# A change to a kernel

A Trainium2 kernel in raw Bass for eight cores. Each change is traced through the code before it is run; then its result is given, and at the end why.

## The inputs

From the reference program:

~~~python
kernel_name = 'mk_sandwich_d1_jaxref_2048_87a14f'
def setup_inputs(seed: int = 0):
    np.random.seed(seed)
    _w = jnp.asarray
    def _L0_attn_setup():
        import jax, jax.numpy as jnp
        import numpy as np
        HIDDEN = 2048
        NUM_HEADS = 16
        HEAD_DIM = HIDDEN // NUM_HEADS
        key = jax.random.key(seed)
        ks = jax.random.split(key, 5)
        B, S = (2, 2048)
        scale = 1.0 / np.sqrt(HIDDEN)
        return {'hidden_states': jax.random.normal(ks[0], (B, S, HIDDEN), dtype=jnp.float32), 'wq': jax.random.normal(ks[1], (HIDDEN, HIDDEN), dtype=jnp.float32) * scale, 'wk': jax.random.normal(ks[2], (HIDDEN, HIDDEN), dtype=jnp.float32) * scale, 'wv': jax.random.normal(ks[3], (HIDDEN, HIDDEN), dtype=jnp.float32) * scale, 'wo': jax.random.normal(ks[4], (HIDDEN, HIDDEN), dtype=jnp.float32) * scale}
    _L0_attn_in = _L0_attn_setup()
    def _L0_ffn_setup():
        import jax, jax.numpy as jnp
        import numpy as np
        def _sparsify_2to4(h):
            B, S, I = h.shape
            g = h.reshape(B, S, I // 4, 4)
            a = jnp.abs(g)
            _, idx = jax.lax.top_k(a, 2)
            pos = jnp.arange(4)
            mask = (pos == idx[..., 0:1]) | (pos == idx[..., 1:2])
            return (g * mask.astype(g.dtype)).reshape(B, S, I)
        key = jax.random.key(seed)
        k1, k2, k3, k4 = jax.random.split(key, 4)
        B, S, H, I = (4, 2048, 2048, 8192)
        x = jax.random.normal(k1, (B, S, H), dtype=jnp.float32)
        w_gate = jax.random.normal(k2, (H, I), dtype=jnp.float32) / np.sqrt(H)
        w_up = jax.random.normal(k3, (H, I), dtype=jnp.float32) / np.sqrt(H)
        w_down = jax.random.normal(k4, (I, H), dtype=jnp.float32) / np.sqrt(I)
        return {'x': x, 'w_gate': w_gate, 'w_up': w_up, 'w_down': w_down}
    _L0_ffn_in = _L0_ffn_setup()
    _d = {
        "L0_attn_hidden_states": _L0_attn_in["hidden_states"],
        "L0_attn_wq": _L0_attn_in["wq"],
        "L0_attn_wk": _L0_attn_in["wk"],
        "L0_attn_wv": _L0_attn_in["wv"],
        "L0_attn_wo": _L0_attn_in["wo"],
        "L0_ffn_w_gate": _L0_ffn_in["w_gate"],
        "L0_ffn_w_up": _L0_ffn_in["w_up"],
        "L0_ffn_w_down": _L0_ffn_in["w_down"],
    }
    _x0 = _d["L0_attn_hidden_states"]
    _d["L0_attn_hidden_states"] = jax.random.normal(jax.random.fold_in(jax.random.key(seed), 1), (16, 2048, 2048), dtype=_x0.dtype)
    del _x0
    return _d
~~~

## The kernel

This version passes the check below. Parts that the changes do not touch are left out, as marked.

~~~python
import math
import numpy as np
import ml_dtypes
from contextlib import ExitStack
import concourse.bass as bass
import concourse.mybir as mybir
from concourse.bass_utils import run_bass_kernel_spmd
F32 = mybir.dt.float32
I32 = mybir.dt.int32
BF16 = mybir.dt.bfloat16
AF = mybir.ActivationFunctionType
ALU = mybir.AluOpType
AX = mybir.AxisListType
NCORES = 8
NB = 2
S = 2048
D = 2048
NT = S // 128
NH = 16
HD = 128
DI = 8192
NIC = DI // 128
NHC = D // 128
NHEAD = NB * NH
NTT = NB * NT
NGRP = NTT // 4
# ... lines 27 to 29 left out
SLOTS = 20
PAIR0 = [0, 2, 6, 12, 20]
UNIT0 = [0, 4, 8, 16, 24]
GROUP_OF = [0] * 2 + [1] * 4 + [2] * 6 + [3] * 8
# ... lines 34 to 44 left out
    j, half = divmod(i, 2)
# ... lines 46 to 60 left out
BURSTS = []
STEP_BURSTS = {}
for _step in range(-1, NHEAD):
    STEP_BURSTS[_step] = len(BURSTS)
    _nh = _step + 1
    if _nh >= NHEAD:
# ... lines 67 to 72 stand in the diff
            BURSTS.append(("q", _nh, _qd))
            BURSTS.append(("k", _nh, _qd))
            for _i in range(4):
                BURSTS.append(("v", _nh // 4, 4 * _qd + _i))
# ... lines 77 to 88 stand in the diff
def pieces_in(step, slot):
    n = 2 * (STEP_BURSTS[step + 1] - STEP_BURSTS[step])
    if n == 48:
# ... lines 92 to 99 stand in the diff
def pieces_before(step, slot):
    return sum(pieces_in(step, s) for s in range(slot))
# ... lines 102 to 105 left out
FIRST_STATS = {4: 0, 8: 1, 12: 2, 16: 3}
FIRST_NORM = {5: 0, 9: 1, 13: 2, 17: 3}
FIRST_ADD = {6: 0, 10: 1, 14: 2, 18: 3}
FIRST_NORM2 = {7: 0, 11: 1, 15: 2, 19: 3}
# ... lines 110 to 116 left out
def build_program():
    nc = bass.Bass("TRN2", target_bir_lowering=False)
    x_in = nc.dram_tensor("x", [NTT, 128, D], F32, kind="ExternalInput").ap()
# ... lines 120 to 127 left out
    c_mask = nc.dram_tensor("c_mask", [128, 128], F32, kind="ExternalInput").ap()
    y_out = nc.dram_tensor("y", [NTT, 128, D], F32, kind="ExternalOutput").ap()
    wq_b = nc.dram_tensor("wq_b", [NH, 128, NHC, 128], BF16, kind="Internal").ap()
    wk_b = nc.dram_tensor("wk_b", [NH, 128, NHC, 128], BF16, kind="Internal").ap()
    wv_b = nc.dram_tensor("wv_b", [4, 128, NHC, 512], BF16, kind="Internal").ap()
    wo_b = nc.dram_tensor("wo_b", [NHC, 128, D], BF16, kind="Internal").ap()
# ... lines 134 to 140 stand in the diff
    base = 16512
    def at(name, shape, dt, off):
        return nc.alloc_sbuf_tensor_at(name, shape, dt, offset=base + off)
    lnT = at("lnT", [128, NHC, S], BF16, 0)
    V = at("V", [128, 2, NT, 512], BF16, 65536)
# ... lines 146 to 148 left out
    P = at("P", [128, 17408], BF16, 147456)
    PTs = at("PTs", [128, 4, 2, 512], BF16, 182272)
    Osb = at("Osb", [128, 2, 512], BF16, 190464)
    xl = at("xl", [128, D], F32, 192512)
    xh = at("xh", [128, D], BF16, 200704)
    xA = at("xA", [128, 4, D], F32, 147456)
    xhA = at("xhA", [128, 2, D], BF16, 182272)
    wo_res = at("wo_res", [128, NHC, D], BF16, 0)
    otq0 = at("otq0", [128, NH, 512], BF16, 98304)
# ... lines 158 to 172 stand in the diff
    zs = at("zs", [128, 4, 8], F32, 205696)
    dm = at("dm", [128, 4, 8], F32, 205824)
# ... lines 175 to 177 left out
    bsA = at("bsA", [128, 4, 6], F32, 206272)
    mvA = at("mvA", [128, 4, 2], F32, 207360)
    rsA = at("rsA", [128, 4], F32, 206432)
    nbA = at("nbA", [128, 4], F32, 206464)
    bsB = at("bsB", [128, 4, 6], F32, 206496)
    mvB = at("mvB", [128, 4, 2], F32, 207392)
    rsB = at("rsB", [128, 4], F32, 206656)
    nbB = at("nbB", [128, 4], F32, 206688)
    bsF = at("bsF", [128, 4, 4, 6], F32, 206720)
    mvF = at("mvF", [128, 4, 2], F32, 207104)
# ... lines 188 to 193 stand in the diff
        return stack.enter_context(nc.psum_tensor(name, shape, dt))
    with ExitStack() as s1:
        SB = [ps(f"SB{i}", [128, 1024], F32, s1) for i in range(2)]
        PR = [ps(f"PR{i}", [128, 512], F32, s1) for i in range(2)]
        PT = ps("PT", [128, 2, 512], BF16, s1)
# ... lines 199 to 204 stand in the diff
        return ctx.enter_context(nc.semaphore(name))
    s_cst = sem("s_cst")
# ... lines 207 to 210 left out
    s_stA = sem("s_stA")
# ... lines 212 to 217 left out
    s_xn = sem("s_xn")
    s_xhs = sem("s_xhs")
    s_tr = [sem(f"s_tr{i}") for i in range(4)]
# ... lines 221 to 230 left out
    s_pr = sem("s_pr")
    s_ev = sem("s_ev")
# ... lines 233 to 238 left out
    s_t = sem("s_t")
    s_te = sem("s_te")
    s_pv = sem("s_pv")
    s_oev = sem("s_oev")
    s_ost = [sem(f"s_ost{i}") for i in range(2)]
    s_wol = [sem(f"s_wol{i}") for i in range(4)]
    s_oq0 = sem("s_oq0")
# ... lines 246 to 270 stand in the diff
        g.dma_start(g_mask[:], c_mask).then_inc(s_cst, 16)
        g.dma_start(g_id[:], c_id).then_inc(s_cst, 16)
# ... lines 273 to 279 left out
        def cast_qk(h, done):
            g.dma_start(wq_b[h], wq_f[h]).then_inc(done, 16)
# ... lines 282 to 297 left out
        for step in range(NHEAD):
# ... lines 299 to 312 left out
            for _ in range(2 if step < 14 else 4):
                if gu_done < NIC:
                    cast_gu()
                elif wd_done < NIC // 2:
# ... lines 317 to 353 stand in the diff
        for t in range(NT):
            if t >= 4:
                sp.wait_ge(s_nA, t - 3)
            sp.dma_start(xA[:, t % 4, :], x_in[t]).then_inc(s_xA[t % 4], 16)
        def x1_load(t):
            if t > 0:
# ... lines 360 to 369 stand in the diff
            sp.wait_ge(s_oev, u + 1)
            sp.dma_start(ot_s[4 * b + grp, :, h, :], Osb[:, u % 2, :]).then_inc(s_ost[u % 2], 16)
        def lnT_quarter(q):
# ... lines 373 to 381 stand in the diff
                sp.wait_ge(s_cwo, 64)
            sp.dma_start(wo_res[:, :, oq * 512:(oq + 1) * 512],
                         wo_b[:, :, oq * 512:(oq + 1) * 512].rearrange(
                             "c p f -> p c f")).then_inc(s_wol[oq], 16)
        def x0_load(tt):
            if tt > 0:
                sp.wait_ge(s_add, tt)
            sp.dma_start(xl[:], x_in[tt]).then_inc(s_x0, 16)
        def x0_store(tt):
            sp.wait_ge(s_add, tt + 1)
            sp.dma_start(xp_s[tt], attn0[:, tt % 2, :]).then_inc(s_xps0[tt % 2], 16)
            if tt < 3:
                x0_load(tt + 1)
        def gu_load(k):
            par = k % 2
            if k == 0:
                sp.wait_ge(s_cgu, 16 * NIC)
                sp.wait_ge(s_s, 24 * NHEAD)
            for pj, src in enumerate((wg_b, wu_b)):
                if k >= 2:
                    sp.wait_ge(s_gu, 2 * (k - 2) + pj + 1)
                sp.dma_start(wgu[:, par, pj], src[k % NIC]).then_inc(s_wgu[par][pj], 16)
        x1_load(0)
        for step in range(NHEAD):
# ... lines 406 to 426 left out
            if step == NHEAD - 3:
                sp.wait_ge(s_ost[0], 16 * 2 * NH)
                sp.wait_ge(s_pr, BURST_NO[("v", 7, NT - 1)] + 1)
# ... lines 430 to 433 left out
            if step == NHEAD - 1:
                x0_store(0)
            o_store(4 * step + 1)
            if step == NHEAD - 2:
                wo_quarter(1)
# ... lines 439 to 452 stand in the diff
            if step == NHEAD - 2:
# ... lines 454 to 461 stand in the diff
                sp.wait_ge(s_pv, SLOTS * NHEAD)
            else:
                sp.wait_ge(s_gu, 2 * NIC * (gi - 1))
            if gi == 4:
                for i in range(2):
                    sp.wait_ge(s_ost[i], 16 * 2 * NHEAD)
            elif gi < 4:
                sp.wait_ge(s_ost[gi % 2], 16 * 2 * NH)
# ... lines 470 to 486 stand in the diff
                    gu_load(gi * NIC + idx)
                if idx == 8 and gi + 1 < NGRP:
                    otq_load(gi + 1)
            if gi == 0:
                sp.wait_ge(s_pr, NBURST)
            nblk = 40 if gi + 1 < NGRP else 32
            for i in range(nblk):
                if gi == 0 and i == 8:
                    sp.wait_ge(s_cwd, 16 * (NIC // 2))
                block_load(gi, i)
    def tensor_program(te):
        te.wait_ge(s_cst, 32)
        def ln_transpose(t):
            te.wait_ge(s_nA, t + 1)
            for half in range(2):
                if t > 0:
                    te.wait_ge((s_evd, s_eva)[half], t)
                for j in range(8):
                    hc = half * 8 + j
                    tr = te.transpose(PA[half][:, j * 128:(j + 1) * 128],
                                      xhA[:, t % 2, hc * 128:(hc + 1) * 128], g_id[:])
                tr.then_inc(s_trA, 1)
        def piece(k):
            n, half = divmod(k, 2)
            kind, which, part = BURSTS[n]
# ... lines 512 to 518 stand in the diff
                        te.wait_ge(s_wol[part], 16)
                elif kind == "v":
                    qd, batch = part // 4, which // 4
                    if which == 0:
                        te.wait_ge(s_wv0, 16)
                    else:
                        te.wait_ge(s_wv, 16 * which)
                else:
                    qd, batch = part, which // NH
                    if which < 2:
# ... lines 529 to 541 stand in the diff
                                   wo_res[:, hc, part * 512:(part + 1) * 512],
                                   start=(hc == 0), stop=(hc == NHC - 1))
                elif kind == "v":
                    mm = te.matmul(PR[n % 2][:], lnT[:, hc, part * 128:(part + 1) * 128],
                                   wv[:, hc, :], start=(hc == 0), stop=(hc == NHC - 1))
                else:
                    mm = te.matmul(PR[n % 2][:], wqk[:, which % 2, int(kind == "k"), hc, :],
# ... lines 549 to 609 left out
        for step in range(NHEAD):
            for slot in range(SLOTS):
# ... lines 612 to 617 left out
                if slot > 0:
                    pv(step, slot - 1)
# ... lines 620 to 631 stand in the diff
                for pj in range(2):
                    te.wait_ge(s_wgu[par][pj], 16 * (k // 2 + 1))
# ... lines 634 to 638 left out
                    elif gi > 0:
                        te.wait_ge(s_ffo, evicted - 4)
# ... lines 641 to 646 left out
            for ph, (kind, oq) in enumerate(phases(gi)):
                bank = bank_gu if ph % 2 else 4 - bank_gu
                if ph == 0 and gi > 0:
                    te.wait_ge(s_ffo, evicted)
                elif ph == 0:
                    te.wait_ge(s_oev, 4 * NHEAD)
                    te.wait_ge(s_ev, NBURST)
                elif ph == 1:
                    te.wait_ge(s_h, NIC * (gi + 1))
                else:
                    te.wait_ge(s_ffo, evicted + 4 * (ph - 1))
# ... lines 658 to 665 stand in the diff
                        ic = ib * 8 + c
                        for tt in range(4):
                            if kind == "wo":
# ... lines 669 to 675 stand in the diff
                    mm.then_inc(s_blk, 1)
                    blk += 1
    def scalar_program(sc):
        sc.wait_ge(s_eps, 1)
        def ln_std(t):
            sc.wait_ge(s_vA, t + 1)
            sc.activation(stA[:, t % 4:t % 4 + 1], mvA[:, t % 4, 1:2], AF.Sqrt,
                          bias=g_eps[:, 0:1]).then_inc(s_sqA, 1)
        def ln_norm(t):
            sc.wait_ge(s_stA, t + 1)
            if t >= 2:
                sc.wait_ge(s_trA, 2 * (t - 2) + 2)
            sc.activation(xhA[:, t % 2, :], xA[:, t % 4, :], AF.Identity,
                          bias=nbA[:, t % 4:t % 4 + 1],
                          scale=rsA[:, t % 4:t % 4 + 1]).then_inc(s_nA, 1)
        def ln_evict(t):
            sc.wait_ge(s_trA, 2 * t + 2)
            sc.activation(lnT[:, 8:16, t * 128:(t + 1) * 128],
                          PA[1].ap().rearrange("p (c f) -> p c f", c=8),
                          AF.Identity).then_inc(s_eva, 1)
# ... lines 696 to 702 stand in the diff
                sc.activation(attn0[:, which % 2, part * 512:(part + 1) * 512], PR[n % 2][:],
                              AF.Identity).then_inc(s_ev, 1)
            elif kind == "v":
                if which >= 2 and part == 0:
                    sc.wait_ge(s_pv, SLOTS * 4 * (which - 1))
                sc.activation(V[:, which % 2, part, :], PR[n % 2][:], AF.Identity).then_inc(s_ev, 1)
            else:
                if which >= 2 and part == 0:
                    sc.wait_ge(s_s, 24 * (which - 1))
                sc.activation(qk[:, which % 2, int(kind == "k"), part * 512:(part + 1) * 512],
                              PR[n % 2][:], AF.Identity,
                              scale=SCALE if kind == "q" else 1.0).then_inc(s_ev, 1)
        def exp_unit(head, grp, i):
# ... lines 716 to 718 left out
            off = p_off(4 * grp + j) + k0
            sc.wait_ge(s_nm, s + 1)
            if head > 0 and i == 0:
                sc.wait_ge(s_t, SLOTS * (head - 1) + PAIR0[grp + 1])
# ... lines 723 to 728 stand in the diff
        def o_evict(u):
            sc.wait_ge(s_pv, SLOTS * (u // 4) + PAIR0[u % 4 + 1])
# ... lines 731 to 736 stand in the diff
                          bias=nbA[:, tt:tt + 1], scale=rsA[:, tt:tt + 1]).then_inc(s_n1, 1)
# ... lines 738 to 749 stand in the diff
            ln_norm(t)
            if t > 0:
                ln_evict(t - 1)
        for n in range(24):
            qd, i = divmod(n, 6)
# ... lines 755 to 762 left out
            if qd == 3:
                for k in ((0, 1), (2, 3), (4,), (5,), (6,), (7,))[i]:
                    exp_unit(0, k // 4, k % 4)
        for step in range(NHEAD):
# ... lines 767 to 784 stand in the diff
        def w_norm1(q):
            sc.wait_ge(s_stW, q + 1)
            sc.activation(ffo[:, q % 4, :], ffo[:, q % 4, :], AF.Identity,
                          bias=nbA[:, q % 4:q % 4 + 1],
                          scale=rsA[:, q % 4:q % 4 + 1]).then_inc(s_n1, 1)
# ... lines 790 to 801 stand in the diff
            sc.wait_ge(s_ost[i], 16 * 2 * NHEAD)
        def f_norm(q):
            sc.wait_ge(s_stF, q + 1)
            sc.activation(ffo[:, q % 4, :], ffo[:, q % 4, :], AF.Identity,
                          bias=nbF[:, q % 4:q % 4 + 1],
                          scale=rsF[:, q % 4:q % 4 + 1]).then_inc(s_nF, 1)
        for gi in range(NGRP):
# ... lines 809 to 819 left out
            for ph, (kind, oq) in enumerate(phases(gi)):
                bank = bank_gu if ph % 2 else 4 - bank_gu
                blk += 2 if kind == "wo" else 8
                for tt in range(4):
                    if tt < 3:
                        sc.wait_ge(s_dn, 24 * gi + 3 * ph + tt + 1)
                    else:
                        sc.wait_ge(s_blk, blk)
                    if ph == 0 and gi > 0:
# ... lines 829 to 841 stand in the diff
        v.memset(g_eps[:], LNEPS).then_inc(s_eps, 1)
        chained = 0
        def chain(ins):
            nonlocal chained
# ... lines 846 to 855 stand in the diff
            chain(v.tensor_scalar(a.bitcast(I32), ve.bitcast(I32), 1, None,
                                  ALU.logical_shift_right))
            chain(v.tensor_scalar(rs.bitcast(I32), a.bitcast(I32), -1, 0x5F3759DF, ALU.mult,
                                  ALU.add))
            for _ in range(3):
                chain(v.tensor_tensor(a, rs, rs, ALU.mult))
                chain(v.scalar_tensor_tensor(b, a, -0.5, ve, ALU.mult, ALU.mult))
                chain(v.scalar_tensor_tensor(rs, b, 1.5, rs, ALU.add, ALU.mult))
        def ln_evict(t):
            v.wait_ge(s_trA, 2 * t + 1)
            v.tensor_copy(lnT[:, 0:8, t * 128:(t + 1) * 128],
# ... lines 867 to 874 stand in the diff
            col = unit_slot(grp, i)
            sb = SB[s % 2]
            v.wait_ge(s_s, s + 1)
            if diag:
                chain(v.tensor_tensor(sb[:, w - 128:w], sb[:, w - 128:w], g_mask[:], ALU.add))
# ... lines 880 to 906 left out
        def pt_evict(head, slot):
            grp = GROUP_OF[slot]
            i = slot - PAIR0[grp]
            n = SLOTS * head + slot
            v.wait_ge(s_t, n + 1)
            if n >= 4:
                v.wait_ge(s_pv, n - 3)
            if 2 * i < 4 * grp:
                v.tensor_copy(PTs[:, n % 4], PT[:]).then_inc(s_te, 1)
            else:
                off = (2 * i - 4 * grp) * 128
                v.tensor_copy(PTs[:, n % 4, 0, off:512], PT[:, 0, off:512])
                v.tensor_copy(PTs[:, n % 4, 1, off + 128:512],
                              PT[:, 1, off + 128:512]).then_inc(s_te, 1)
        def x1_stats(t, part):
            if part == 0:
                v.wait_ge(s_xl, 16 * (t + 1))
            for c in (2 * part, 2 * part + 1):
                st = v.bn_stats(bsB[:, c, :], xl[:, c * 512:(c + 1) * 512])
            chain(st)
        def x1_norm(t):
# ... lines 928 to 934 stand in the diff
            for c in range(4):
# ... lines 936 to 954 stand in the diff
            v.tensor_tensor(attn0[:, tt % 2, :], attn0[:, tt % 2, :], xl[:],
# ... lines 956 to 961 stand in the diff
                v.wait_ge(s_nA, t - 3)
            for c in range(4):
                st = v.bn_stats(bsA[:, c, :], xA[:, t % 4, c * 512:(c + 1) * 512])
            chain(st)
            v.bn_aggr(mvA[:, t % 4, :], bsA[:]).then_inc(s_vA, 1)
# ... lines 967 to 979 left out
        for step in range(NHEAD):
            for slot in range(SLOTS):
                for head, grp, i in f_units(step, slot):
                    row_max(head, grp, i)
                if slot == 3:
# ... lines 985 to 991 stand in the diff
                if slot == 4:
                    row_scale(step, 2)
# ... lines 994 to 1008 left out
                if step < NT // 2:
# ... lines 1010 to 1012 left out
                        x1_norm(2 * step)
                    if slot in (13, 14):
# ... lines 1015 to 1046 stand in the diff
        for gi in range(NGRP):
            bank_gu = 4 * (gi % 2)
            for idx in range(NIC):
                c4, sub = divmod(idx, 4)
                k = gi * NIC + idx
                par = idx % 2
                v.wait_ge(s_sg, k + 1)
                v.wait_ge(s_gu, 2 * k + 2)
                v.tensor_tensor(hbuf[:, sub, :], sg[:, par, :], PB[bank_gu + 2 * par + 1][:],
                                ALU.mult).then_inc(s_h, 1)
# ... lines 1057 to 1071 left out
                for s4 in range(4):
                    ge = v.tensor_tensor(habs[:, s4, :], habs[:, s4, :], htmp[:, 0, :], ALU.is_ge)
                chain(ge)
                for s4 in range(4):
                    v.tensor_tensor(hspT[:, 4 * c4 + s4, :], hbuf[:, s4, :], habs[:, s4, :],
# ... lines 1077 to 1086 stand in the diff
        block.tensor(tensor_program)
        block.vector(vector_program)
# ... lines 1089 to 1136 left out
~~~

## The check

Each version is built for the chip and then run in the instruction-level simulator with its race detector on. The run must end, and the outputs must be finite and agree with the reference within bounds. A version can fail by a data race, a semaphore race, a deadlock, NaN or inf, wrong values, a read of memory that it has not written, or a refusal by the build. The simulator fills memory that was never written with NaN and refuses most reads of bytes that still belong to an earlier tile.

## Change 1, to the kernel above

~~~diff
--- before.py
+++ after.py
@@ -67,6 +67,12 @@
         for _tt in range(4):
             for _oq in range(4):
                 BURSTS.append(("o", _tt, _oq))
+                if _oq == 0 and _tt >= 2:
+                    BURSTS.append(("z", _tt - 2, 0))
+                    BURSTS.append(("z", _tt - 2, 1))
+        for _tt in (2, 3):
+            BURSTS.append(("z", _tt, 0))
+            BURSTS.append(("z", _tt, 1))
         continue
     if _step in (-1, 15):
         for _qd in range(4):
@@ -77,12 +83,18 @@
     else:
         for _qd in range(4):
             BURSTS.append(("q", _nh, _qd))
+            if _qd == 3 and _step < NT // 2:
+                BURSTS.append(("x", 2 * _step, 0))
+                BURSTS.append(("x", 2 * _step, 1))
             BURSTS.append(("k", _nh, _qd))
         for _g in range(1, 8):
             _s0, _n = v_group_step(_g)
             if _n == 4 and _s0 <= _step < _s0 + 4:
                 for _i in range(4):
                     BURSTS.append(("v", _g, 4 * (_step - _s0) + _i))
+                    if _i == 1 and _step < NT // 2:
+                        BURSTS.append(("x", 2 * _step + 1, 0))
+                        BURSTS.append(("x", 2 * _step + 1, 1))
 NBURST = len(BURSTS)
 STEP_BURSTS[NHEAD] = NBURST
 BURST_NO = {key: n for n, key in enumerate(BURSTS)}
@@ -92,8 +104,10 @@
         return 3 if slot < 8 else 2
     if n == 24:
         return 2 if slot < 4 else 1
+    if step == NHEAD - 1:
+        return {9: 6, 13: 6, 16: 0, 17: 4, 18: 0, 19: 4}.get(slot, 2)
     if n == 32:
-        return 2 if slot < 16 else 0
+        return {4: 1, 5: 1, 6: 1, 7: 1, 8: 1, 9: 1, 13: 1, 14: 1, 15: 1, 16: 1, 17: 4}.get(slot, 2)
     if n == 16:
         return 0 if slot in (13, 15, 17, 19) else 1
     return 0
@@ -134,7 +148,7 @@
     wg_b = nc.dram_tensor("wg_b", [NIC, 128, NHC, 128], BF16, kind="Internal").ap()
     wu_b = nc.dram_tensor("wu_b", [NIC, 128, NHC, 128], BF16, kind="Internal").ap()
     wd_b = nc.dram_tensor("wd_b", [NIC, 128, D], BF16, kind="Internal").ap()
-    x1_s = nc.dram_tensor("x1_s", [NT, 128, D], BF16, kind="Internal").ap()
+    x1_s = nc.dram_tensor("x1_s", [4, 128, NHC, 512], BF16, kind="Internal").ap()
     ot_s = nc.dram_tensor("ot_s", [NGRP, 128, NH, 512], BF16, kind="Internal").ap()
     xp_s = nc.dram_tensor("xp_s", [NTT, 128, D], F32, kind="Internal").ap()
     ctx = ExitStack()
@@ -158,15 +172,18 @@
     attn0 = at("attn0", [128, 2, D], F32, 114688)
     hspT = at("hspT", [128, NIC, 512], BF16, 0)
     lnT2 = at("lnT2", [128, 2, NHC, 512], BF16, 65536)
-    wdc = at("wdc", [128, 2, 8, 512], BF16, 98304)
+    wdc = [at("wdc0", [128, 8, 512], BF16, 98304), at("wdc1", [128, 8, 512], BF16, 106496),
+           at("wdc2", [128, 8, 512], BF16, 196608)]
     hbuf = at("hbuf", [128, 4, 512], BF16, 114688)
     habs = at("habs", [128, 4, 512], BF16, 118784)
     htmp = at("htmp", [128, 4, 512], BF16, 122880)
     sg = at("sg", [128, 2, 512], F32, 126976)
     wgu = at("wgu", [128, 2, 2, NHC, 128], BF16, 131072)
     ffo = at("ffo", [128, 4, D], F32, 147456)
-    xr = [at("xr0", [128, D], F32, 180224), at("xr1", [128, D], F32, 192512)]
-    xh2 = [at("xh2a", [128, D], BF16, 200704), at("xh2b", [128, D], BF16, 188416)]
+    xr = [at("xr0", [128, D], F32, 180224), at("xr1", [128, D], F32, 188416),
+          at("xr2", [128, D], F32, 65536), at("xr3", [128, D], F32, 73728)]
+    xh2 = at("xh2", [128, 4, D], BF16, 114688)
+    xT = at("xT", [128, NHC, 128], BF16, 207872)
     g_mask = at("g_mask", [128, 128], F32, 204800)
     g_id = at("g_id", [128, 128], BF16, 205312)
     nm = at("nm", [128, 4, 8], F32, 205568)
@@ -188,6 +205,8 @@
     rsF = at("rsF", [128, 4], F32, 207136)
     nbF = at("nbF", [128, 4], F32, 207168)
     stA = at("stA", [128, 4], F32, 207200)
+    stB = at("stB", [128, 4], F32, 207232)
+    stF = at("stF", [128, 4], F32, 207424)
     g_eps = at("g_eps", [128, 1], F32, 207264)
     nw = at("nw", [128, 4, 4], F32, 207296)
     def ps(name, shape, dt, stack):
@@ -199,6 +218,11 @@
         OT = ps("OT", [128, 512], F32, s1)
     with ExitStack() as s0:
         PA = [ps(f"PA{i}", [128, 1024], BF16, s0) for i in range(2)]
+    with ExitStack() as s2:
+        ps("below", [128, 2048], F32, s2)
+        PRb = [ps(f"PRb{i}", [128, 1024], BF16, s2) for i in range(2)]
+    with ExitStack() as s4:
+        PBb = [ps(f"PBb{i}", [128, 1024], BF16, s4) for i in range(8)]
     with ExitStack() as s3:
         PB = [ps(f"PB{i}", [128, 512], F32, s3) for i in range(8)]
     def sem(name):
@@ -246,25 +270,32 @@
     s_oq = sem("s_oq")
     s_x0 = sem("s_x0")
     s_stW = sem("s_stW")
+    s_vW = sem("s_vW")
+    s_rW = sem("s_rW")
+    s_v2 = sem("s_v2")
+    s_r2 = sem("s_r2")
+    s_vF = sem("s_vF")
+    s_rF = sem("s_rF")
     s_n1 = sem("s_n1")
     s_add = sem("s_add")
     s_st2 = sem("s_st2")
     s_n2 = sem("s_n2")
     s_xps0 = [sem(f"s_xps0{i}") for i in range(2)]
     s_xps = [sem(f"s_xps{i}") for i in range(4)]
-    s_tr2 = [sem(f"s_tr2{i}") for i in range(2)]
+    s_turn = sem("s_turn")
+    s_tev = sem("s_tev")
     s_wgu = [[sem(f"s_wgu{i}{j}") for j in range(2)] for i in range(2)]
     s_gu = sem("s_gu")
     s_sg = sem("s_sg")
     s_h = sem("s_h")
     s_hsp = sem("s_hsp")
-    s_wd = [sem(f"s_wd{i}") for i in range(2)]
+    s_wd = [sem(f"s_wd{i}") for i in range(3)]
     s_dn = sem("s_dn")
     s_blk = sem("s_blk")
     s_ffo = sem("s_ffo")
     s_stF = sem("s_stF")
     s_nF = sem("s_nF")
-    s_xr = [sem(f"s_xr{i}") for i in range(2)]
+    s_xr = [sem(f"s_xr{i}") for i in range(4)]
     s_radd = sem("s_radd")
     s_yo = [sem(f"s_yo{i}") for i in range(4)]
     def gpsimd_program(g):
@@ -317,37 +348,56 @@
                     cast_wd()
         while wd_done < NIC // 2:
             cast_wd()
-        adds = []
-        for gi in range(NGRP + 1):
-            if gi > 0:
-                adds += [("y", 4 * (gi - 1) + tt) for tt in range(4)]
-            if gi + 1 < NGRP:
-                adds += [("x", 4 * (gi + 1) + tt) for tt in range(4)]
-        def xr_load(n):
-            kind, q = adds[n]
+        def x_load(n, q):
             if n >= 2:
                 g.wait_ge(s_radd, n - 1)
             else:
                 g.wait_ge(s_pv, SLOTS * NHEAD)
                 g.wait_ge(s_add, 4)
-            if kind == "x":
-                g.dma_start(xr[n % 2][:], x_in[q]).then_inc(s_xr[n % 2], 16)
+                for i in range(2):
+                    g.wait_ge(s_ost[i], 16 * 2 * NHEAD)
+            g.dma_start(xr[n % 2][:], x_in[q]).then_inc(s_xr[n % 2], 16)
+        def xp_load(n, q, slot):
+            if slot == n % 2:
+                g.wait_ge(s_radd, n - 1)
             else:
-                if q < 4:
-                    g.wait_ge(s_xps0[q % 2], 32)
-                else:
-                    g.wait_ge(s_xps[q % 4], 16 * (q // 4))
-                g.dma_start(xr[n % 2][:], xp_s[q]).then_inc(s_xr[n % 2], 16)
-        xr_load(0)
-        xr_load(1)
-        for n, (kind, q) in enumerate(adds):
+                g.wait_ge(s_gu, 2 * NIC * (NGRP - 1))
+            if q < 4:
+                g.wait_ge(s_xps0[q % 2], 32)
+            else:
+                g.wait_ge(s_xps[q % 4], 16 * (q // 4))
+            g.dma_start(xr[slot][:], xp_s[q]).then_inc(s_xr[slot], 16)
+        def y_store(n, q):
             g.wait_ge(s_radd, n + 1)
-            if kind == "x":
-                g.dma_start(xp_s[q], ffo[:, q % 4, :]).then_inc(s_xps[q % 4], 16)
+            g.dma_start(y_out[q], ffo[:, q % 4, :]).then_inc(s_yo[q % 4], 16)
+        for gi in range(NGRP):
+            n0 = 8 * gi
+            if gi == 0:
+                x_load(0, 4)
+                x_load(1, 5)
             else:
-                g.dma_start(y_out[q], ffo[:, q % 4, :]).then_inc(s_yo[q % 4], 16)
-            if n + 2 < len(adds):
-                xr_load(n + 2)
+                for tt in range(4):
+                    n = n0 - 4 + tt
+                    y_store(n, 4 * (gi - 1) + tt)
+                    if tt < 2:
+                        xp_load(n + 2, 4 * (gi - 1) + tt + 2, n % 2)
+                    elif gi + 1 < NGRP:
+                        x_load(n + 2, 4 * (gi + 1) + tt - 2)
+                if gi + 1 == NGRP:
+                    for tt in range(4):
+                        xp_load(n0 + tt, 4 * gi + tt, tt)
+            if gi + 1 < NGRP:
+                for tt in range(4):
+                    n = n0 + tt
+                    q = 4 * (gi + 1) + tt
+                    g.wait_ge(s_radd, n + 1)
+                    g.dma_start(xp_s[q], ffo[:, tt, :]).then_inc(s_xps[tt], 16)
+                    if tt < 2:
+                        x_load(n + 2, q + 2)
+                for tt in range(2):
+                    xp_load(n0 + 4 + tt, 4 * gi + tt, tt)
+        for tt in range(4):
+            y_store(8 * (NGRP - 1) + tt, 4 * (NGRP - 1) + tt)
         for i in range(4):
             g.wait_ge(s_yo[i], 16 * NGRP)
     def sync_program(sp):
@@ -360,10 +410,9 @@
                 sp.wait_ge(s_xn, t)
             sp.dma_start(xl[:], x_in[NT + t]).then_inc(s_xl, 16)
         def x1_store(t):
-            sp.wait_ge(s_xn, t + 1)
-            sp.dma_start(x1_s[t], xh[:]).then_inc(s_xhs, 16)
-            if t + 1 < NT:
-                x1_load(t + 1)
+            sp.wait_ge(s_ev, BURST_NO[("x", t, 1)] + 1)
+            sp.dma_start(x1_s[t // 4, :, :, (t % 4) * 128:(t % 4 + 1) * 128], xT[:]).then_inc(
+                s_xhs, 16)
         def o_store(u):
             head, grp = divmod(u, 4)
             b, h = divmod(head, NH)
@@ -373,9 +422,7 @@
             sp.wait_ge(s_pr, BURST_NO[("k", NH - 1, q)] + 1)
             if q == 0:
                 sp.wait_ge(s_xhs, 16 * NT)
-            for t in range(4 * q, 4 * q + 4):
-                sp.dma_start_transpose(lnT[:, :, t * 128:(t + 1) * 128], x1_s[t]).then_inc(
-                    s_tr[q], 16)
+            sp.dma_start(lnT[:, :, q * 512:(q + 1) * 512], x1_s[q]).then_inc(s_tr[q], 16)
         def wo_quarter(oq):
             sp.wait_ge(s_pr, BURST_NO[("k", NHEAD - 1, oq)] + 1)
             if oq == 0:
@@ -439,14 +486,19 @@
                 wo_quarter(2)
             if step == NHEAD - 1:
                 x0_store(1)
+                gu_load(0)
+                gu_load(1)
                 x0_store(2)
             if step < NT // 2:
+                x1_load(2 * step + 1)
                 x1_store(2 * step)
             if step == NH - 2:
                 lnT_quarter(1)
                 lnT_quarter(2)
             o_store(4 * step + 2)
             if step < NT // 2:
+                if 2 * step + 2 < NT:
+                    x1_load(2 * step + 2)
                 x1_store(2 * step + 1)
             if step == NH - 2:
                 lnT_quarter(3)
@@ -454,8 +506,6 @@
                 wo_quarter(3)
             if step == NHEAD - 1:
                 x0_store(3)
-                gu_load(0)
-                gu_load(1)
         o_store(4 * NHEAD - 1)
         def otq_load(gi):
             if gi == 1:
@@ -470,17 +520,17 @@
             sp.dma_start(lnT2[:, gi % 2], ot_s[gi]).then_inc(s_oq, 16)
         def block_load(gi, i):
             k = blocks_before(gi) + i
-            if k >= 2:
-                sp.wait_ge(s_blk, k - 1)
+            if k >= 3:
+                sp.wait_ge(s_blk, k - 2)
             if i < 8 and gi + 1 < NGRP:
                 oq, ib = divmod(i, 2)
                 src = wo_b
             else:
                 oq, ib = divmod(i - 8 if gi + 1 < NGRP else i, 8)
                 src = wd_b
-            sp.dma_start(wdc[:, k % 2],
+            sp.dma_start(wdc[k % 3][:],
                          src[ib * 8:(ib + 1) * 8, :, oq * 512:(oq + 1) * 512].rearrange(
-                             "c p f -> p c f")).then_inc(s_wd[k % 2], 16)
+                             "c p f -> p c f")).then_inc(s_wd[k % 3], 16)
         for gi in range(NGRP):
             for idx in range(NIC):
                 if gi * NIC + idx >= 2:
@@ -512,7 +562,11 @@
             if half == 0:
                 if n >= 2:
                     te.wait_ge(s_ev, n - 1)
-                if kind == "o":
+                if kind == "x":
+                    te.wait_ge(s_xn, which + 1)
+                elif kind == "z":
+                    te.wait_ge(s_n2, which + 1)
+                elif kind == "o":
                     if n == STEP_BURSTS[NHEAD - 1]:
                         te.wait_ge(s_oq0, 16)
                     if which == 0:
@@ -529,13 +583,21 @@
                         te.wait_ge(s_w0[which], 32)
                     else:
                         te.wait_ge(s_wqk[which % 2], 32 * (which // 2))
-                if kind == "o":
+                if kind in "oxz":
                     pass
                 elif batch == 0:
                     te.wait_ge(s_evd, 4 * qd + 4)
                     te.wait_ge(s_eva, 4 * qd + 4)
                 else:
-                    te.wait_ge(s_tr[qd], 64)
+                    te.wait_ge(s_tr[qd], 16)
+            if kind in "xz":
+                for j in range(4 * half, 4 * half + 4):
+                    hc = 8 * part + j
+                    mm = te.transpose(PRb[n % 2][:, j * 128:(j + 1) * 128],
+                                      xh[:, hc * 128:(hc + 1) * 128], g_id[:])
+                if half == 1:
+                    mm.then_inc(s_pr, 1)
+                return
             for hc in range(8 * half, 8 * half + 8):
                 if kind == "o":
                     mm = te.matmul(PR[n % 2][:], otq0[:, hc, which * 128:(which + 1) * 128],
@@ -620,12 +682,27 @@
                 elif step > 0:
                     pv(step - 1, SLOTS - 1)
         pv(NHEAD - 1, SLOTS - 1)
+        def turn_tiles(gi, pair, bank):
+            if pair == 0:
+                te.wait_ge(s_ffo, 32 * gi + 20)
+            for j in range(4):
+                tt, half = 2 * pair + j // 2, j % 2
+                te.wait_ge(s_n2, 4 * (gi + 1) + tt + 1)
+                if pair == 1:
+                    te.wait_ge(s_tev, 8 * gi + j + 1)
+                for c in range(8):
+                    hc = 8 * half + c
+                    tr = te.transpose(PBb[bank + j][:, c * 128:(c + 1) * 128],
+                                      xh2[:, tt, hc * 128:(hc + 1) * 128], g_id[:])
+                tr.then_inc(s_turn, 1)
         te.wait_ge(s_exp, 24 * NHEAD)
         for gi in range(NGRP):
             bank_gu = 4 * (gi % 2)
             evicted = 32 * gi
-            for i in range(2):
-                te.wait_ge(s_tr2[i], 32 * (gi + 1))
+            if gi == 0:
+                te.wait_ge(s_ev, NBURST)
+            else:
+                te.wait_ge(s_tev, 8 * gi)
             for idx in range(NIC):
                 k = gi * NIC + idx
                 par = idx % 2
@@ -658,8 +735,12 @@
                 if kind == "wo" and oq == 0:
                     te.wait_ge(s_oq, 16 * (gi + 1))
                 nrow = NHC if kind == "wo" else NIC
+                if kind == "dn" and oq == 2 and gi + 1 < NGRP:
+                    te.wait_ge(s_tev, 8 * (gi + 1))
                 for ib in range(nrow // 8):
-                    te.wait_ge(s_wd[blk % 2], 16 * (blk // 2 + 1))
+                    if kind == "dn" and oq == 1 and gi + 1 < NGRP and ib in (3, 5):
+                        turn_tiles(gi, (ib - 3) // 2, 4 - bank_gu)
+                    te.wait_ge(s_wd[blk % 3], 16 * (blk // 3 + 1))
                     if kind == "dn" and oq == 0:
                         te.wait_ge(s_hsp, NIC * gi + 8 * (ib + 1))
                     for c in range(8):
@@ -669,7 +750,7 @@
                                 left = lnT2[:, (gi + 1) % 2, ic, tt * 128:(tt + 1) * 128]
                             else:
                                 left = hspT[:, ic, tt * 128:(tt + 1) * 128]
-                            mm = te.matmul(PB[bank + tt][:], left, wdc[:, blk % 2, c, :],
+                            mm = te.matmul(PB[bank + tt][:], left, wdc[blk % 3][:, c, :],
                                            start=(ic == 0), stop=(ic == nrow - 1))
                             if ic == nrow - 1 and tt < 3:
                                 mm.then_inc(s_dn, 1)
@@ -696,7 +777,17 @@
         def burst_evict(n):
             kind, which, part = BURSTS[n]
             sc.wait_ge(s_pr, n + 1)
-            if kind == "o":
+            if kind == "x":
+                if which > 0 and part == 0:
+                    sc.wait_ge(s_xhs, 16 * which)
+                sc.activation(xT[:, 8 * part:8 * part + 8, :],
+                              PRb[n % 2].ap().rearrange("p (c f) -> p c f", c=8),
+                              AF.Identity).then_inc(s_ev, 1)
+            elif kind == "z":
+                sc.activation(lnT2[:, 0, 8 * part:8 * part + 8, which * 128:(which + 1) * 128],
+                              PRb[n % 2].ap().rearrange("p (c f) -> p c f", c=8),
+                              AF.Identity).then_inc(s_ev, 1)
+            elif kind == "o":
                 if which >= 2 and part == 0:
                     sc.wait_ge(s_xps0[which % 2], 16)
                     sc.wait_ge(s_st2, which - 1)
@@ -723,6 +814,19 @@
             sc.activation(P[:, off:off + w], SB[s % 2][:, 0:w], AF.Exp,
                           bias=nm[:, grp, col:col + 1],
                           accum_out=zs[:, grp, col:col + 1]).then_inc(s_exp, 1)
+        def last_pt_evict(slot):
+            grp = GROUP_OF[slot]
+            i = slot - PAIR0[grp]
+            n = SLOTS * (NHEAD - 1) + slot
+            sc.wait_ge(s_t, n + 1)
+            sc.wait_ge(s_pv, n - 3)
+            if 2 * i < 4 * grp:
+                sc.activation(PTs[:, n % 4], PT[:], AF.Identity).then_inc(s_te, 1)
+            else:
+                off = (2 * i - 4 * grp) * 128
+                sc.activation(PTs[:, n % 4, 0, off:512], PT[:, 0, off:512], AF.Identity)
+                sc.activation(PTs[:, n % 4, 1, off + 128:512], PT[:, 1, off + 128:512],
+                              AF.Identity).then_inc(s_te, 1)
         def exp_halves(head, grp):
             sc.wait_ge(s_dm, 2 * head + grp - 1)
             sc.activation(em[:, grp, :], dm[:, grp, :], AF.Exp).then_inc(s_em, 1)
@@ -731,6 +835,9 @@
             if u >= 2:
                 sc.wait_ge(s_ost[u % 2], 16 * (u // 2))
             sc.activation(Osb[:, u % 2, :], OT[:], AF.Identity).then_inc(s_oev, 1)
+        def std(out, var, ready, done, n, count):
+            sc.wait_ge(ready, n)
+            sc.activation(out, var, AF.Sqrt, bias=g_eps[:, 0:1]).then_inc(done, count)
         def first_norm(tt):
             sc.wait_ge(s_stW, tt + 1)
             sc.activation(attn0[:, tt % 2, :], attn0[:, tt % 2, :], AF.Identity,
@@ -738,12 +845,9 @@
         def first_norm2(tt):
             sc.wait_ge(s_st2, tt + 1)
             if tt > 0:
-                sc.wait_ge(s_tr2[(tt - 1) % 2], 16 * ((tt - 1) // 2 + 1))
+                sc.wait_ge(s_pr, BURST_NO[("z", tt - 1, 1)] + 1)
             sc.activation(xh[:], attn0[:, tt % 2, :], AF.Identity,
                           bias=nbB[:, tt:tt + 1], scale=rsB[:, tt:tt + 1]).then_inc(s_n2, 1)
-            sc.wait_ge(s_n2, tt + 1)
-            sc.dma_start_transpose(lnT2[:, 0, :, tt * 128:(tt + 1) * 128], xh[:]).then_inc(
-                s_tr2[tt % 2], 16)
         ln_std(0)
         for t in range(4):
             ln_std(t + 1)
@@ -767,18 +871,26 @@
             for slot in range(SLOTS):
                 for head, grp, i in f_units(step, slot):
                     exp_unit(head, grp, i)
+                if step == NHEAD - 1 and slot % 2 == 1:
+                    last_pt_evict(slot)
                 if slot == 3:
                     exp_halves(step, 2)
                 if slot == 9:
                     exp_halves(step, 3)
+                if step == NHEAD - 1 and slot in FIRST_NORM2:
+                    first_norm2(FIRST_NORM2[slot])
                 for n in bursts_done_in(step, slot):
                     burst_evict(n)
                 if slot in (2, 6, 12):
                     o_evict(4 * step + GROUP_OF[slot] - 1)
+                if step == NHEAD - 1 and slot in FIRST_STATS:
+                    tt = FIRST_STATS[slot]
+                    std(stA[:, tt:tt + 1], mvA[:, tt, 1:2], s_vW, s_rW, tt + 1, 1)
+                if step == NHEAD - 1 and slot in FIRST_ADD:
+                    tt = FIRST_ADD[slot]
+                    std(stB[:, tt:tt + 1], mvB[:, tt, 1:2], s_v2, s_r2, tt + 1, 1)
                 if step == NHEAD - 1 and slot in FIRST_NORM:
                     first_norm(FIRST_NORM[slot])
-                if step == NHEAD - 1 and slot in FIRST_NORM2:
-                    first_norm2(FIRST_NORM2[slot])
                 if slot == 0 and step > 0:
                     o_evict(4 * step - 1)
         o_evict(4 * NHEAD - 1)
@@ -790,12 +902,16 @@
         def w_norm2(q):
             gq, tt = divmod(q, 4)
             sc.wait_ge(s_st2, q + 1)
-            sc.wait_ge(s_tr2[q % 2], 16 * (q // 2))
-            sc.activation(xh2[q % 2][:], ffo[:, tt, :], AF.Identity,
+            sc.activation(xh2[:, tt, :], ffo[:, tt, :], AF.Identity,
                           bias=nbB[:, tt:tt + 1], scale=rsB[:, tt:tt + 1]).then_inc(s_n2, 1)
-            sc.wait_ge(s_n2, q + 1)
-            sc.dma_start_transpose(lnT2[:, gq % 2, :, tt * 128:(tt + 1) * 128],
-                                   xh2[q % 2][:]).then_inc(s_tr2[q % 2], 16)
+        def turn_evict(gi, bank):
+            for m in range(8):
+                tt, half = divmod(m, 2)
+                sc.wait_ge(s_turn, 8 * gi + m + 1)
+                sc.activation(
+                    lnT2[:, (gi + 1) % 2, 8 * half:8 * half + 8, tt * 128:(tt + 1) * 128],
+                    PBb[bank + m % 4].ap().rearrange("p (c f) -> p c f", c=8),
+                    AF.Identity).then_inc(s_tev, 1)
         sc.wait_ge(s_t, SLOTS * NHEAD)
         for i in range(2):
             sc.wait_ge(s_xps0[i], 32)
@@ -829,13 +945,22 @@
                         sc.wait_ge(s_yo[tt], 16 * gi)
                     elif kind == "dn" and oq == 0:
                         sc.wait_ge(s_xps[tt], 16 * (gi + 1))
+                        sc.wait_ge(s_n2, 4 * (gi + 1) + tt + 1)
                     sc.activation(ffo[:, tt, oq * 512:(oq + 1) * 512], PB[bank + tt][:],
                                   AF.Identity).then_inc(s_ffo, 1)
+                if kind == "dn" and oq == 0 and gi + 1 < NGRP:
+                    turn_evict(gi, 4 - bank_gu)
                 if kind == "wo" and oq == 3:
+                    q = 4 * (gi + 1)
+                    std(stF[:], mvF[:, :, 1], s_vW, s_rW, q + 4, 4)
                     for tt in range(4):
-                        w_norm1(4 * (gi + 1) + tt)
+                        w_norm1(q + tt)
                     for tt in range(4):
-                        w_norm2(4 * (gi + 1) + tt)
+                        std(stB[:, tt:tt + 1], mvB[:, tt, 1:2], s_v2, s_r2, q + tt + 1, 1)
+                        if tt > 0:
+                            w_norm2(q + tt - 1)
+                    w_norm2(q + 3)
+            std(stF[:], mvF[:, :, 1], s_vF, s_rF, 4 * gi + 4, 4)
         for tt in range(4):
             f_norm(4 * (NGRP - 1) + tt)
     def vector_program(v):
@@ -846,10 +971,9 @@
             chained += 1
             ins.then_inc(s_dve, 1)
             v.wait_ge(s_dve, chained)
-        def inverse_std(st, mv, rs, nb, done):
+        def inverse_std(st, mean, rs, nb, done, count):
             chain(v.reciprocal(rs, st))
-            v.scalar_tensor_tensor(nb, mv[:, 0:1], -1.0, rs, ALU.mult,
-                                   ALU.mult).then_inc(done, 1)
+            v.scalar_tensor_tensor(nb, mean, -1.0, rs, ALU.mult, ALU.mult).then_inc(done, count)
         def newton_rsqrt(rs, var, n):
             ve, a, b = nw[:, 0, 0:n], nw[:, 1, 0:n], nw[:, 2, 0:n]
             chain(v.tensor_scalar_add(ve, var, LNEPS))
@@ -867,8 +991,8 @@
                           PA[0].ap().rearrange("p (c f) -> p c f", c=8)).then_inc(s_evd, 1)
         def ln_finish(t):
             v.wait_ge(s_sqA, t + 1)
-            inverse_std(stA[:, t % 4:t % 4 + 1], mvA[:, t % 4], rsA[:, t % 4:t % 4 + 1],
-                        nbA[:, t % 4:t % 4 + 1], s_stA)
+            inverse_std(stA[:, t % 4:t % 4 + 1], mvA[:, t % 4, 0:1], rsA[:, t % 4:t % 4 + 1],
+                        nbA[:, t % 4:t % 4 + 1], s_stA, 1)
         def row_max(head, grp, i):
             s = unit_no(head, grp, i)
             j, k0, w, diag = unit_shape(grp, i)
@@ -928,7 +1052,7 @@
             chain(v.bn_aggr(mvB[:, 0, :], bsB[:]))
             newton_rsqrt(rsB[:, 0:1], mvB[:, 0, 1:2], 1)
             if t > 0:
-                v.wait_ge(s_xhs, 16 * t)
+                v.wait_ge(s_pr, BURST_NO[("x", t - 1, 1)] + 1)
             v.tensor_scalar(xh[:], xl[:], mvB[:, 0, 0:1], rsB[:, 0:1], ALU.subtract,
                             ALU.mult).then_inc(s_xn, 1)
         def second_stats(q, tile):
@@ -936,19 +1060,22 @@
                 st = v.bn_stats(bsB[:, c, :], tile[:, c * 512:(c + 1) * 512])
             chain(st)
             tt = q % 4
-            chain(v.bn_aggr(mvB[:, tt, :], bsB[:]))
-            newton_rsqrt(rsB[:, tt:tt + 1], mvB[:, tt, 1:2], 1)
-            v.scalar_tensor_tensor(nbB[:, tt:tt + 1], mvB[:, tt, 0:1], -1.0, rsB[:, tt:tt + 1],
-                                   ALU.mult, ALU.mult).then_inc(s_st2, 1)
+            v.bn_aggr(mvB[:, tt, :], bsB[:]).then_inc(s_v2, 1)
+            v.wait_ge(s_v2, q + 1)
+        def second_shift(q):
+            tt = q % 4
+            v.wait_ge(s_r2, q + 1)
+            inverse_std(stB[:, tt:tt + 1], mvB[:, tt, 0:1], rsB[:, tt:tt + 1], nbB[:, tt:tt + 1],
+                        s_st2, 1)
         def first_stats(tt):
             for c in range(4):
                 v.wait_ge(s_ev, BURST_NO[("o", tt, c)] + 1)
                 st = v.bn_stats(bsA[:, c, :], attn0[:, tt % 2, c * 512:(c + 1) * 512])
             chain(st)
-            chain(v.bn_aggr(mvA[:, tt, :], bsA[:]))
-            newton_rsqrt(rsA[:, tt:tt + 1], mvA[:, tt, 1:2], 1)
-            v.scalar_tensor_tensor(nbA[:, tt:tt + 1], mvA[:, tt, 0:1], -1.0, rsA[:, tt:tt + 1],
-                                   ALU.mult, ALU.mult).then_inc(s_stW, 1)
+            v.bn_aggr(mvA[:, tt, :], bsA[:]).then_inc(s_vW, 1)
+            v.wait_ge(s_rW, tt + 1)
+            inverse_std(stA[:, tt:tt + 1], mvA[:, tt, 0:1], rsA[:, tt:tt + 1], nbA[:, tt:tt + 1],
+                        s_stW, 1)
         def first_add(tt):
             v.wait_ge(s_n1, tt + 1)
             v.wait_ge(s_x0, 16 * (tt + 1))
@@ -956,6 +1083,7 @@
                             ALU.add).then_inc(s_add, 1)
             v.wait_ge(s_add, tt + 1)
             second_stats(tt, attn0[:, tt % 2, :])
+            second_shift(tt)
         for t in range(NT):
             v.wait_ge(s_xA[t % 4], 16 * (t // 4 + 1))
             if t >= 4:
@@ -985,7 +1113,8 @@
                     half_shifts(step, 2)
                 if slot == 9:
                     half_shifts(step, 3)
-                pt_evict(step, slot)
+                if step < NHEAD - 1 or slot % 2 == 0:
+                    pt_evict(step, slot)
                 if slot == 0:
                     row_scale(step, 1)
                     scale_p(1, 0)
@@ -1015,32 +1144,30 @@
                         x1_stats(2 * step + 1, slot - 13)
                     if slot == 15:
                         x1_norm(2 * step + 1)
-        def residual(n, tt):
-            v.wait_ge(s_xr[n % 2], 16 * (n // 2 + 1))
-            v.tensor_tensor(ffo[:, tt, :], ffo[:, tt, :], xr[n % 2][:],
+        def residual(n, tt, slot):
+            v.wait_ge(s_xr[slot], 16 * (n // 2 + 1) if slot == n % 2 else 16)
+            v.tensor_tensor(ffo[:, tt, :], ffo[:, tt, :], xr[slot][:],
                             ALU.add).then_inc(s_radd, 1)
         def w_add(q):
             n = 8 * (q // 4 - 1) + q % 4
             v.wait_ge(s_n1, q + 1)
-            residual(n, q % 4)
+            residual(n, q % 4, n % 2)
             v.wait_ge(s_radd, n + 1)
             second_stats(q, ffo[:, q % 4, :])
         def f_add(q):
             n = (8 * (q // 4) + 4 if q // 4 < NGRP - 1 else 8 * (NGRP - 1)) + q % 4
             v.wait_ge(s_nF, q + 1)
-            residual(n, q % 4)
-        def output_stats(done, gi, ph, rs, nb):
+            residual(n, q % 4, n % 2 if q < NTT - 4 else q % 4)
+        def output_stats(var, inv, done, gi, ph, rs, nb):
             for oq in range(4):
                 for tt in range(4):
                     v.wait_ge(s_ffo, 32 * gi + 4 * (ph + oq) + tt + 1)
                     st = v.bn_stats(bsF[:, tt, oq, :], ffo[:, tt, oq * 512:(oq + 1) * 512])
             chain(st)
             for tt in range(4):
-                ag = v.bn_aggr(mvF[:, tt, :], bsF[:, tt])
-            chain(ag)
-            newton_rsqrt(rs, mvF[:, :, 1], 4)
-            v.scalar_tensor_tensor(nb, mvF[:, :, 0], -1.0, rs, ALU.mult,
-                                   ALU.mult).then_inc(done, 4)
+                v.bn_aggr(mvF[:, tt, :], bsF[:, tt]).then_inc(var, 1)
+            v.wait_ge(inv, 4 * gi + 4 if inv is s_rF else 4 * gi + 8)
+            inverse_std(stF[:], mvF[:, :, 0], rs, nb, done, 4)
         for i in range(2):
             v.wait_ge(s_xps0[i], 32)
         v.wait_ge(s_n2, 4)
@@ -1077,10 +1204,13 @@
                                     ALU.mult).then_inc(s_hsp, 1)
                 v.wait_ge(s_hsp, k + 1)
             if gi + 1 < NGRP:
-                output_stats(s_stW, gi, 0, rsA[:], nbA[:])
+                output_stats(s_vW, s_rW, s_stW, gi, 0, rsA[:], nbA[:])
                 for tt in range(4):
                     w_add(4 * (gi + 1) + tt)
-            output_stats(s_stF, gi, 4 if gi + 1 < NGRP else 0, rsF[:], nbF[:])
+                    if tt > 0:
+                        second_shift(4 * (gi + 1) + tt - 1)
+                second_shift(4 * (gi + 1) + 3)
+            output_stats(s_vF, s_rF, s_stF, gi, 4 if gi + 1 < NGRP else 0, rsF[:], nbF[:])
         for tt in range(4):
             f_add(4 * (NGRP - 1) + tt)
     with nc.Block() as block:
~~~

### Trace

1. Hunks in order.
 - BURSTS gains "z" bursts in step 31 and "x" bursts in steps 0 to 7.
 - `pieces_in` gets a branch for `step == NHEAD - 1` and a new 32-piece table.
 - x1_s changes shape to [4,128,NHC,512].
 - SBUF: wdc becomes three buffers, xr four; xh2, xT, stB and stF are placed.
 - PSUM: PRb over banks 4 and 5, PBb over all eight.
 - Semaphores: s_vW, s_rW, s_v2, s_r2, s_vF, s_rF, s_turn, s_tev are new; s_tr2 goes.
 - GpSimd: the residual loads and stores are rewritten.
 - Sync: x1_store stores xT, lnT_quarter is a plain DMA, gu_load(0) and gu_load(1) come earlier, block_load goes modulo 3.
 - Tensor: "x"/"z" transposes and `turn_tiles`.
 - Scalar: evictions of x/z, `last_pt_evict`, `std`, `turn_evict`, first_norm2 moved up.
 - Vector: Sqrt on Scalar replaces most newton_rsqrt calls; odd slots of step 31 lose pt_evict.

2. SBUF space. xT ends at 207872 + 16*128*2 = 211968; with base 16512 that is 228480, against 224 KiB = 229376. It fits with 896 bytes to spare. xr0 covers 180224 to 188416, xr1 to 196608, wdc2 to 204800, where g_mask begins. stB is 207232 to 207248, before g_eps at 207264; stF is 207424 to 207440, after mvB ends at 207424.

3. PSUM. SB takes banks 0 to 3, PR 4 and 5, PT 6, OT 7. "below" is 8192 bytes, so PRb falls on banks 4 and 5, the same as PR with the same n % 2. A bf16 transpose writes bf16, as the Trainium skill's PSUM page asks of transposes, and `te.wait_ge(s_ev, n - 1)` guards the bank's reuse.

4. GpSimd adds. Loads run n = 0,1 | 2,3 | 4,5 | 6,7 | 8,9 and so on. At gi = 6: n0 = 48, x_load(50), x_load(51), xp_load(52), xp_load(53). At gi = 7: xp_load(54), xp_load(55), then 56 to 59 on slots 0 to 3. Slot 0 receives n = 0,2,..,56, which is 29 loads, and `16 * (n // 2 + 1)` at n = 56 is 16*29. Slots 2 and 3 alias lnT2[:,0]; does group 6 still read it? `g.wait_ge(s_gu, 2 * NIC * (NGRP - 1))` waits out its gate and up matmuls. That closes it.

5. Late statistics. s_vW gets 4 from first_stats and 4 per group; Scalar's wait q + 4 = 4(gi+1) + 4 matches, and Vector's `4 * gi + 8` on s_rW matches. w_add(1) runs before second_shift(0), and Scalar runs std(1) before w_norm2(0), so neither engine waits on an item behind itself.

6. Schedule of x in steps 0 to 7. Where a group-1 or group-2 v quarter falls in the step, there are 8 + 4 + 4 = 16 bursts, 32 pieces. The table sums 9*2 + 10*1 + 4 = 32. The even x tile is burst 7, piece 14, in slot 10; the odd one is burst 12, piece 24, in slot 17, after `x1_norm(2 * step + 1)` in slot 15. v_group_step and the slot of x1_norm(2 * step) are left out.

7. Schedule of step 31. Bursts: 16 "o", plus z0 (2) after o(2,0), z1 (2) after o(3,0), and z2, z3 (4) at the end: 24 bursts, n = 48. `pieces_in` tests in this order: `if n == 48:` → `return 3 if slot < 8 else 2`, then n == 24, and only then `if step == NHEAD - 1`. The first test is met with n = 48, so the new table, whose entries also sum to 14*2 + 6 + 6 + 4 + 4 = 48, is never reached. Step 31 runs 3 pieces per slot in slots 0 to 7 and 2 afterwards.

8. Is the faster table harmful? Local burst numbers: o(0,*) 0–3, o(1,*) 4–7, o(2,0) 8, z(0,0) 9, z(0,1) 10. Burst b has pieces 2b and 2b+1. Slot 5 holds pieces 15, 16, 17, so o(2,0) finishes in slot 5; slot 6 holds 18, 19, 20, so z(0,0) finishes there. With the table that was written, nine slots of 2 pieces give 18: o(2,0) would end in slot 8 and z(0,0) begin in slot 9.

9. Scalar in slot 5. The order is exp units, last_pt_evict(5), burst evictions, then `first_norm(FIRST_NORM[slot])`, which is first_norm(0). The eviction of o(2,0) has which = 2, part = 0, and waits `s_xps0[0]` ≥ 16 and `s_st2` ≥ which - 1 = 1. s_st2 comes from Vector's second_shift(0), called by first_add(0), which waits `s_n1` ≥ 1. s_n1 is raised only by first_norm(0), behind the eviction on Scalar's own queue. second_shift(0) also waits s_r2 ≥ 1, from `std(stB...)` in Scalar's slot 6. Likewise s_xps0[0] needs x0_store(0), which waits s_add ≥ 1 from first_add(0). Scalar therefore waits for its own later instructions.

10. Does this depend on bursts_done_in, whose body is left out? Its name and use give bursts completed in that slot. If evictions lagged one slot, the o(2,0) eviction would stand in slot 6 ahead of std(stB) for tile 0, which FIRST_ADD places after the bursts in slot 6; second_shift(0) needs it, so the circle stays.

11. A second circle. z(0,0) in Tensor's slot 6 waits `s_n2` ≥ 1, from first_norm2(0) in Scalar's slot 7, while Scalar's slot-6 eviction of z(0,0) waits for that burst's s_pr. It lies behind the first circle.

12. Remaining places. last_pt_evict keeps the PTs guard `s_pv, n - 3`, and s_te increments from two engines would be ordered through s_t, if Tensor still waits on s_te before reusing PT in its left-out lines. wdc modulo 3 agrees in Sync (`s_blk, k - 2`) and Tensor (`blk // 3 + 1`). The turn banks 4 - bank_gu wait on `s_ffo, 32 * gi + 20`, which is 16 wo and 4 dn evictions.

13. Ranking. The step-31 branch lies behind `if n == 48`, so in slot 5 Scalar should stall on s_st2 with first_norm(0) queued behind it. The stall follows from program order on any schedule, after 31 heads complete. No memory fault was found before it. The forecast is a deadlock.

Verdict before the run: it deadlocks (chance of passing: 4 in 100).

### Result

The version deadlocked.

~~~text
DeadlockException: Deadlock detected!
simulate(): machine quiescent with 5 timeline(s) still parked — deadlock:
  Core 0: ACT waits for SP, SP waits for DVE, DVE waits for ACT.
  Core 0: ACT is stuck at I-64642 (EventSemaphore, just before kernel.py:794): s_xps00 (Sem171) is 0 and must be >= 16. SP I-68180 (DMACopy, kernel.py:439) would add 16, but comes 1 instruction after I-68179, where SP is stuck; 1 more instruction would add to it.
  Core 0: SP is stuck at I-68179 (EventSemaphore, just before kernel.py:439): s_add (Sem168) is 0 and must be >= 1. DVE I-55285 (TensorTensor, kernel.py:1082) would add 1, but comes 2 instructions after I-55283, where DVE is stuck; 3 more instructions would add to it.
  Core 0: DVE is stuck at I-55283 (EventSemaphore, just before kernel.py:1082): s_n1 (Sem167) is 0 and must be >= 1. ACT I-64646 (Activation, kernel.py:843) would add 1, but comes 4 instructions after I-64642, where ACT is stuck; 31 more instructions would add to it.
  Core 0: PE is stuck at I-18059 (EventSemaphore, just before kernel.py:596): s_n2 (Sem170) is 0 and must be >= 1. ACT I-64664 (Activation, kernel.py:849) would add 1, but comes 22 instructions after I-64642, where ACT is stuck; 31 more instructions would add to it.
  Core 0: PL is stuck at I-67409 (EventSemaphore, just after kernel.py:324): s_pv (Sem149) is 625 and must be >= 640. PE I-18076 (Matmult, kernel.py:653) would add 1, but comes 17 instructions after I-18059, where PE is stuck; 14 more instructions would add to it.
~~~

## Trying a fix

Steps 7 to 9 found it: the n == 48 test catches step 31. ACT's s_xps00 wait at I-64642 is the o(2,0) eviction's; SP's s_add and DVE's s_n1 close the ring at I-64646, first_norm(0). PE's s_n2 is step 11's circle. Step 31 must reach its own table.

~~~diff
--- before.py
+++ after.py
@@ -101,5 +101,5 @@
 def pieces_in(step, slot):
     n = 2 * (STEP_BURSTS[step + 1] - STEP_BURSTS[step])
-    if n == 48:
+    if n == 48 and step < NHEAD - 1:
         return 3 if slot < 8 else 2
     if n == 24:
~~~

Step 31 takes its own table, whose entries sum to 48. o(2,0) ends in slot 8, z(0,*) in slot 9, o(3,0) in slot 12, z1 in slot 13, z2 in slot 17 and z3 in slot 19, each behind its norm. Step 15 keeps its split. Six pieces in one slot need the slot's transposes ahead of them in left-out Tensor lines, and the group phases have never run, so a hidden race is the main risk. Chance of passing: 77 in 100.

The patched version failed with a data race.

~~~text
RaceCondition: Single-core race (core 0)
WRITE(attn0_57) without proper synchronization with prior op READ(attn0_57) which is Activation instruction #1436, but this WRITE is only synchronized with Activation instructions through #1435.
Prior Instruction I-64656 : ACT Activation out=[dt.bfloat16@xh_52_set:[[2048, 128], [1, 2048]]] in=[dt.float32@attn0_57_set:[[4096, 128], [1, 2048]], dt.float32@nbB_90_set:[[4, 128], [1, 1]], dt.float32@rsB_89_set:[[4, 128], [1, 1]], 0] func=ActivationFunctionType.Identity  update:S[s_n2]++1
Current Instruction I-64664 : ACT Activation out=[dt.float32@attn0_57_set:[[4096, 128], [1, 512]]] in=[dt.float32@PR0_set:[[512, 128], [1, 512]], 0, 1, 0] func=ActivationFunctionType.Identity  update:S[s_ev]++1
~~~

### A second try, on top of the first

The first fault is gone: ACT passed the deadlock point, and a race it hid shows. first_norm2(0), I-64656, reads attn0[:, 0, :] and raises s_n2; the o(2,0) eviction, I-64664, writes 512 columns of it. Its waits order the store (s_xps0) and second_shift(0) (s_st2 ≥ 1), both able to precede that read; order on one queue is not accepted as completion. The change deleted `sc.wait_ge(s_n2, tt + 1)` from first_norm2 with the transposing DMA, and that line had also guarded this reuse. The eviction must wait for s_n2 ≥ which - 1: 1 for tile 2, 2 for tile 3. There it leaves ACT free until the buffer is reused. w_norm2 lost the same wait, but its ffo reuse already waits for s_n2 ≥ 4 * (gi + 1) + tt + 1.

~~~diff
--- before.py
+++ after.py
@@ -792,4 +792,5 @@
                     sc.wait_ge(s_xps0[which % 2], 16)
                     sc.wait_ge(s_st2, which - 1)
+                    sc.wait_ge(s_n2, which - 1)
                 sc.activation(attn0[:, which % 2, part * 512:(part + 1) * 512], PR[n % 2][:],
                               AF.Identity).then_inc(s_ev, 1)
~~~

The wait names exactly the activation in the message. It cannot block: first_norm2(0) stands in slot 7 before o(2,0) in slot 8, and first_norm2(1) in slot 11 before o(3,0) in slot 12. Later reuse of attn0 by sg is reached through PE, whose z transposes wait for s_n2. The remaining risk is another unordered pair in the group phases, such as the turn or residual buffers, since no run has reached them. Chance of passing: 77 in 100.

The patched version passed the check.

The run confirms that the two patches together pass, with the group phases reached; it was not run on a chip. Reordering alone raced, while the s_n2 wait was not run alone. Both faults are gone and no part of the change is given up. No run shows that the race would give a wrong value on a chip. The kept s_st2 wait is now redundant, since `first_norm2` itself waits for it before raising s_n2. The first try's placing of the slot's transposes rests on left-out lines.

## Why change 1 failed

Two rules decide it. A wait must precede, on its own engine, nothing that it depends on; this comes from the code, and a chip would hang as well. Before the change step 31 had n = 32 and two pieces per slot in slots 0 to 15, so o(2,0) ended in slot 8, behind first_norm(0).

For the race, the detector takes an earlier activation of the same engine as finished only after an explicit drain or when a wait covers its count, directly or through another engine. The s_st2 count is raised ahead of the read, so it says nothing of the read's end.

The trace in hindsight. Steps 7 to 9 decided the deadlock. Step 13 is false in "Scalar should stall on s_st2": the eviction waits for s_xps0[0] first, and the message shows that count at 0. Step 9 is false in "s_n1 is raised only by first_norm(0)": later first_norm calls and w_norm1 raise it too; first_norm(0) is the first. Step 10 rested on the unprinted bursts_done_in. The first message settles it: the first_norm(0) activation comes four instructions after the stuck wait, so the eviction is in slot 5. Step 11's second circle fits PE stuck on s_n2; in the patched version z(0,0) is in slot 9, after first_norm2(0) in slot 7. Step 12's s_te doubt rested on left-out lines. The race was missed: step 1 lists "first_norm2 moved up" but not the wait that the same hunks removed, and step 9 reads the eviction's waits for deadlock only.

To carry over. When a change adds work to a step whose schedule is chosen by a count, recompute the count and see which branch answers first. Then place each moved item against the same-engine instructions that its waits depend on. When a wait is deleted together with the instruction that it served, look for later reuse of a buffer that it also ordered.
